# A change to a kernel

A Trainium2 kernel in Tile for eight cores. Each change is traced through the code before it is run; then its result is given, and at the end why.

## The inputs

From the reference program:

~~~python
kernel_name = 'mk_flamingo_gated_d1_seqx_r4_6d0349'
~~~

The reference program's inputs, by name, type and shape, before any split over the cores:

~~~text
x: bfloat16 [4, 512, 256]
ctx_1024: bfloat16 [4, 1024, 256]
g_xattn: bfloat16 [1]
g_ffn: bfloat16 [1]
L0_xattn_Wq: bfloat16 [256, 256]
L0_xattn_bq: bfloat16 [256]
L0_xattn_Wk: bfloat16 [256, 256]
L0_xattn_bk: bfloat16 [256]
L0_xattn_Wv: bfloat16 [256, 256]
L0_xattn_bv: bfloat16 [256]
L0_xattn_Wo: bfloat16 [256, 256]
L0_xattn_bo: bfloat16 [256]
L0_ffn_gate_w: bfloat16 [256, 8]
L0_ffn_gate_b: bfloat16 [8]
L0_ffn_sw1: bfloat16 [1, 256, 512]
L0_ffn_sb1: bfloat16 [1, 512]
L0_ffn_sw2: bfloat16 [1, 256, 256]
L0_ffn_sb2: bfloat16 [1, 256]
L0_ffn_rw1: bfloat16 [8, 256, 512]
L0_ffn_rb1: bfloat16 [8, 512]
L0_ffn_rw2: bfloat16 [8, 256, 256]
L0_ffn_rb2: bfloat16 [8, 256]
~~~

## The kernel

This version passes the check below.

~~~python
import numpy as np
import concourse.bass as bass
from concourse import mybir
from concourse.libnrt import (
    PhysicalAddress,
    get_dma_mask_from_physical,
    logical_to_physical_core_id,
)
BF = mybir.dt.bfloat16
FP = mybir.dt.float32
FR = mybir.dt.float32r
HF = mybir.dt.float16
AF = mybir.ActivationFunctionType
ALU = mybir.AluOpType
P = 128
NE = 9
def input_shard_spec():
    return {
        "x": (("core_a", "core_b"), "hbm", None),
        "ctx_1024": (("core_a", "core_b"), None, None),
    }
def kernel(tc, ins, outs):
    nc = tc.nc
    out = outs[0].rearrange("b s d -> (b s) d")
    with (
        tc.tile_pool(name="const", bufs=1) as cp,
        tc.tile_pool(name="work", bufs=2) as wp,
        tc.tile_pool(name="ptp", bufs=4) as ptp,
        tc.tile_pool(name="ps_o", bufs=1, space=bass.MemoryType.PSUM) as ps_o,
        tc.tile_pool(name="ps_w", bufs=3, space=bass.MemoryType.PSUM) as ps_w,
        tc.manual_schedule(),
    ):
        body(tc, nc, ins, out, cp, wp, ptp, ps_o, ps_w)
def body(tc, nc, ins, out, cp, wp, ptp, ps_o, ps_w):
    ps_s = None
    def bank(shape, dt=FP):
        return ps_w.tile(shape, dt, tag="w", name="w")
    def const(shape, dt, name):
        return cp.tile(shape, dt, name=name)
    row = lambda n: ins[n].rearrange("(a b) -> a b", a=1)
    half = lambda n: ins[n].rearrange("(c p) d -> p c d", p=P)
    x_sb = const([P, 2, 256], BF, "x_sb")
    wq = const([P, 2, 256], BF, "wq")
    wT = {n: const([P, 2, 256], BF, "wT_" + n) for n in ("Wk", "Wq", "Wv", "Wo")}
    ctxT = const([P, 2, 1024], BF, "ctxT")
    xs = ins["x"][0].rearrange("(h p) d -> p h d", p=P)
    ctx = ins["ctx_1024"][0]
    tload = nc.sync.dma_start_transpose
    nc.sync.dma_start(out=x_sb[:, 0, :], in_=xs[:, 0, :])
    nc.scalar.dma_start(out=wq[:], in_=half("L0_xattn_Wq"))
    tload(out=wT["Wk"][:], in_=ins["L0_xattn_Wk"][:, :])
    tload(out=ctxT[:, :, 0:256], in_=ctx[0:256, :])
    tload(out=wT["Wv"][:], in_=ins["L0_xattn_Wv"][:, :])
    tload(out=ctxT[:, :, 256:512], in_=ctx[256:512, :])
    tload(out=ctxT[:, :, 512:1024], in_=ctx[512:1024, :])
    nc.sync.dma_start(out=x_sb[:, 1, :], in_=xs[:, 1, :])
    tload(out=wT["Wo"][:], in_=ins["L0_xattn_Wo"][:, :])
    gts = const([P, 2], BF, "gts")
    nc.scalar.dma_start(out=gts[:, 0:1], in_=row("g_xattn").to_broadcast([P, 1]))
    nc.scalar.preload_act_table(AF.Exp)
    ident32 = const([P, P], FP, "ident32")
    ident = const([P, P], BF, "ident")
    identh = const([P, P], HF, "identh")
    hm8 = const([P, 8], FP, "hm8")
    hm = const([P, 4], FP, "hm")
    nc.gpsimd.memset(ident32[:], 1.0)
    nc.gpsimd.affine_select(out=ident32[:], in_=ident32[:], compare_op=ALU.is_equal, fill=0.0, base=0, pattern=[[-1, P]], channel_multiplier=1)
    idle = const([P, 512], BF, "idle")
    nc.vector.memset(idle[:], 0.0)
    brow = const([P, 4, 256], BF, "brow")
    nc.vector.memset(brow[:], 0.0)
    nc.gpsimd.dma_start(out=brow[0:1, 0, :], in_=row("L0_xattn_bq"))
    nc.gpsimd.dma_start(out=brow[0:1, 1, :], in_=row("L0_xattn_bv"))
    nc.gpsimd.memset(hm8[:], 1.0)
    nc.gpsimd.affine_select(out=hm8[:], in_=hm8[:], compare_op=ALU.is_ge, fill=0.0, base=0, pattern=[[-16, 8]], channel_multiplier=1)
    nc.gpsimd.affine_select(out=hm8[:], in_=hm8[:], compare_op=ALU.is_ge, fill=0.0, base=15, pattern=[[16, 8]], channel_multiplier=-1)
    mhalf = const([P, 1], FP, "mhalf")
    nc.vector.memset(mhalf[:], -0.5)
    ebase = const([P, 8], FP, "ebase")
    nc.vector.memset(ebase[:], float(np.e))
    nc.vector.tensor_copy(ident[:], ident32[:])
    nc.vector.tensor_copy(identh[:], ident32[:])
    V = const([P, 8, 16, 17], HF, "V")
    nc.vector.memset(V[:, :, :, 16:17], 1.0)
    b1_pad = const([P, 512], BF, "b1_pad")
    b2_pad = const([P, 256], BF, "b2_pad")
    nc.vector.memset(b1_pad[:], 0.0)
    nc.vector.memset(b2_pad[:], 0.0)
    one0 = lambda n: ident[:, 0:1].to_broadcast([P, n])
    one0h = lambda n: identh[:, 0:1].to_broadcast([P, n])
    b1r = const([P, NE, P], BF, "b1r")
    bot = const([P, 256], HF, "bot")
    cst = const([P, 256], FR, "cst")
    oneR = const([P, P], FR, "oneR")
    gatew = const([P, 2, 8], BF, "gatew")
    w1 = const([P, 2, NE, 512], BF, "w1")
    w2 = const([P, 2, NE, 256], BF, "w2")
    nc.sync.dma_start(out=brow[0:1, 2, :], in_=row("L0_xattn_bo"))
    nc.sync.dma_start(out=gts[:, 1:2], in_=row("g_ffn").to_broadcast([P, 1]))
    nc.sync.dma_start(out=brow[0:1, 3, 0:8], in_=row("L0_ffn_gate_b"))
    nc.sync.dma_start(out=gatew[:], in_=ins["L0_ffn_gate_w"].rearrange("(c p) e -> p c e", p=P))
    nc.sync.dma_start(out=b1_pad[0:8, :], in_=ins["L0_ffn_rb1"][:, :])
    nc.sync.dma_start(out=b1_pad[8:9, :], in_=ins["L0_ffn_sb1"][:, :])
    nc.sync.dma_start(out=b2_pad[0:8, :], in_=ins["L0_ffn_rb2"][:, :])
    nc.sync.dma_start(out=b2_pad[8:9, :], in_=ins["L0_ffn_sb2"][:, :])
    for c in range(2):
        nc.sync.dma_start(out=w1[:, c, 8, :], in_=ins["L0_ffn_sw1"][0][c * P:(c + 1) * P, :])
    for c in range(2):
        nc.sync.dma_start(out=w1[:, c, 0:8, :], in_=ins["L0_ffn_rw1"][:, c * P:(c + 1) * P, :].rearrange("e p f -> p e f"))
    for c in range(2):
        nc.sync.dma_start(out=w2[:, c, 8, :], in_=ins["L0_ffn_sw2"][0][c * P:(c + 1) * P, :])
        nc.sync.dma_start(out=w2[:, c, 0:8, :], in_=ins["L0_ffn_rw2"][:, c * P:(c + 1) * P, :].rearrange("e p f -> p e f"))
    def norm_a(src, safe=False):
        st = wp.tile([P, 6], FP, tag="st", name="st")
        mv = wp.tile([P, 2], FP, tag="mv", name="mv")
        ve = wp.tile([P, 1], FP, tag="ve", name="ve")
        rs = wp.tile([P, 1], FP, tag="rs", name="rs")
        nc.vector.bn_stats(st[:], src)
        nc.vector.bn_aggr(mv[:], st[:])
        nc.vector.tensor_scalar(ve[:], mv[:, 1:2], 1e-5, None, op0=ALU.add)
        if safe:
            nc.scalar.activation(rs[:], ve[:], AF.Sqrt)
            nc.vector.reciprocal(rs[:], rs[:])
        else:
            nc.gpsimd.tensor_tensor(rs[:], ve[:], mhalf[:], op=ALU.pow)
        return mv, rs
    def norm_b(src, dst, mr):
        nc.vector.tensor_scalar(dst, src, mr[0][:, 0:1], mr[1][:], op0=ALU.subtract, op1=ALU.mult)
    woR = wT["Wo"]
    KT = const([P, 2, 1024], HF, "KT")
    QX = const([P, 2, 4, P], HF, "QX")
    QX1 = const([P, 2, 8, P], HF, "QX1")
    xn = const([P, 2, 256], HF, "xn")
    xnT = const([P, 2, 2, P], HF, "xnT")
    def t_wq():
        pt = bank([P, 2, 256], BF)
        for o in range(2):
            for c in range(2):
                nc.tensor.transpose(pt[:, c, o * P:(o + 1) * P], wq[:, o, c * P:(c + 1) * P], ident[:])
        ac_copy(wT["Wq"][:], pt[:])
    Nx = {}
    def t_x(h):
        Nx[h] = norm_a(x_sb[:, h, :])
    def t_x1(h):
        norm_b(x_sb[:, h, :], xn[:, h, :], Nx[h])
    def t_x2(h):
        pt = bank([P, 2, P], HF)
        for c in range(2):
            nc.tensor.transpose(pt[:, c, :], xn[:, h, c * P:(c + 1) * P], identh[:])
        nc.vector.tensor_copy(xnT[:, h, :, :], pt[:])
    def proj_k(m, k0, k1, copy):
        n = (k1 - k0) * P
        pk = bank([P, n])
        for c in range(2):
            nc.tensor.matmul(pk[:], lhsT=wT["Wk"][:, c, m * P:(m + 1) * P], rhs=ctxT[:, c, k0 * P:k1 * P], start=c == 0, stop=c == 1)
        copy(KT[:, m, k0 * P:k1 * P], pk[:])
    Qp = {}
    def proj_q(m, hv, key=0):
        pq = Qp[m, hv, key] = bank([P, P])
        nc.tensor.matmul(pq[:], lhsT=brow[:, 0, m * P:(m + 1) * P], rhs=one0(P), start=True, stop=False)
        for c in range(2):
            nc.tensor.matmul(pq[:], lhsT=wT["Wq"][:, c, m * P:(m + 1) * P], rhs=xnT[:, hv, c, :], start=False, stop=c == 1)
    def expand_q(m, h0, h1, key=0):
        n = h1 - h0
        nc.vector.tensor_tensor(
            QX[:, m, h0:h1, :], Qp[m, 0, key][:].unsqueeze(1).to_broadcast([P, n, P]),
            hm[:, h0:h1].unsqueeze(2).to_broadcast([P, n, P]), op=ALU.mult)
    def expand_act(m, hs, key):
        for h in hs:
            nc.scalar.activation(QX[:, m, h, :], Qp[m, 0, key][:], AF.Copy, scale=hm[:, h:h + 1])
    def expand_q1(m):
        nc.vector.tensor_tensor(
            QX1[:, m, :, :], Qp[m, 1, 0][:].unsqueeze(1).to_broadcast([P, 8, P]),
            hm8[:].unsqueeze(2).to_broadcast([P, 8, P]), op=ALU.mult)
    def proj_v(kt):
        pv = bank([P, 256])
        for c in range(2):
            nc.tensor.matmul(pv[:], lhsT=ctxT[:, c, kt * P:(kt + 1) * P], rhs=wT["Wv"][:, c, :], start=c == 0, stop=c == 1)
        nc.vector.tensor_scalar(
            V[:, kt, :, 0:16], pv[:].rearrange("p (h d) -> p h d", d=16), tg[:, 0:1], None, op0=ALU.mult)
    def order(g):
        hv, r = divmod(g, 16)
        four, r = divmod(r, 8)
        m, i = divmod(r, 4)
        return hv, m, 4 * four + i
    Sb, Pb, Ob = {}, {}, {}
    def score(g):
        hv, m, kt = order(g)
        S = Sb[g] = ps_s.tile([P, 2, 4, P], FP, tag="S", name="S")
        for i in range(2):
            if 16 <= g <= 25:
                nc.tensor.matmul(S[:, i, :, :], lhsT=KT[:, m, kt * P:(kt + 1) * P], rhs=QX1[:, m, 4 * i:4 * i + 4, :], start=True, stop=True)
            else:
                r = slice(64 * i, 64 * i + 64)
                nc.tensor.matmul(S[:, i, :, :], lhsT=KT[r, m, kt * P:(kt + 1) * P], rhs=QX1[r, m, 4 * i:4 * i + 4, :] if hv else QX[r, m, :, :], start=True, stop=True, tile_position=(64 * i, 0))
    def expo(g):
        Pb[g] = ptp.tile([P, 8, P], BF, tag="pt", name="pt")
        nc.scalar.activation(Pb[g][:], Sb.pop(g)[:].rearrange("p a b q -> p (a b) q"), AF.Exp, scale=0.25)
    def pv(g):
        hv, m, kt = order(g)
        if g % 16 == 0:
            Ob[hv] = ps_o.tile([P, 16, 17], FP, tag="O", name="O")
        O, pt = Ob[hv], Pb.pop(g)
        for h in range(8):
            head = m * 8 + h
            nc.tensor.matmul(O[:, head, :], lhsT=pt[:, h, :], rhs=V[:, kt, head, :], start=g % 16 == 0 and h == 0, stop=kt == 7, skip_group_check=True)
    tg = const([P, 2], FP, "tg")
    D = [dict() for _ in range(2)]
    dv_copy = nc.vector.tensor_copy
    ac_copy = nc.scalar.copy
    b1c = const([P, 4, NE], FP, "b1c")
    bvB = const([P, 2, P], HF, "bvB")
    def bias_cols():
        pb = bank([P, 4, NE])
        for f in range(4):
            nc.tensor.matmul(pb[:, f, :], lhsT=b1_pad[:, f * P:(f + 1) * P], rhs=ident[:, 0:NE], start=True, stop=True)
        nc.vector.tensor_copy(b1c[:], pb[:])
        pv_ = bank([P, 2, P])
        for c in range(2):
            nc.tensor.matmul(pv_[:, c, :], lhsT=brow[:, 1, c * P:(c + 1) * P], rhs=one0(P), start=True, stop=True)
        nc.vector.tensor_scalar(bvB[:], pv_[:], tg[:, 0:1], None, op0=ALU.mult)
        nc.vector.tensor_scalar(bot[:], brow[:, 2, :], tg[:, 0:1], None, op0=ALU.mult)
    def out_bias():
        pc = bank([P, 256])
        nc.tensor.matmul(pc[:], lhsT=one0h(P), rhs=bot[:], start=True, stop=False)
        for c in range(2):
            nc.tensor.matmul(pc[:], lhsT=bvB[:, c, :], rhs=woR[:, c, :], start=False, stop=c == 1)
        nc.vector.tensor_copy(cst[:], pc[:])
        nc.vector.tensor_copy(oneR[:], ident32[:, 0:1].to_broadcast([P, P]))
    okt = const([P, 2, 16], BF, "okt")
    cnt = const([1, 1], mybir.dt.int32, "cnt")
    def check_a(hv):
        rc = D[hv]["rc"]
        lo = wp.tile([P, 16], BF, tag="lo", name="lo")
        hi = wp.tile([P, 16], BF, tag="hi", name="hi")
        nc.gpsimd.tensor_scalar(lo[:], rc[:], 1e-30, None, op0=ALU.is_ge)
        nc.gpsimd.tensor_scalar(hi[:], rc[:], 1e30, None, op0=ALU.is_le)
        nc.gpsimd.tensor_tensor(okt[:, hv, :], lo[:], hi[:], op=ALU.mult)
    def check_b():
        pk = bank([1, 32])
        nc.tensor.matmul(pk[:], lhsT=V[:, 0, 0, 16:17], rhs=okt[:].rearrange("p a h -> p (a h)"), start=True, stop=True)
        sm = wp.tile([1, 1], FP, tag="cn", name="cn")
        nc.vector.tensor_reduce(sm[:], pk[:], axis=mybir.AxisListType.X, op=ALU.add)
        nc.vector.tensor_copy(cnt[:], sm[:])
        nc.vector.tensor_scalar(pack[0:1, 512:513], sm[:], 4095.5, None, op0=ALU.is_lt)
    def out_a(hv):
        O = Ob[hv]
        rc = D[hv]["rc"] = wp.tile([P, 16], FP, tag="rc", name="rc")
        nc.vector.reciprocal(rc[:], O[:, :, 16])
        at = D[hv]["at"] = wp.tile([P, 16, 16], HF, tag="at", name="at")
        nc.vector.tensor_tensor(at[:], O[:, :, 0:16], rc[:].unsqueeze(2).to_broadcast([P, 16, 16]), op=ALU.mult)
    def out_b(hv, pa=None):
        pa = bank([P, 2, P], HF) if pa is None else pa
        for c in range(2):
            nc.tensor.transpose(pa[:, c, :], D[hv]["at"][:, 8 * c:8 * c + 8, :].rearrange("p h d -> p (h d)"), identh[:])
        aT = D[hv]["aT"] = wp.tile([P, 2, P], HF, tag="aT", name="aT")
        dv_copy(aT[:], pa[:])
    def out_c0(hv, po=None):
        po = D[hv]["po"] = bank([P, 256]) if po is None else po
        nc.tensor.matmul(po[:], lhsT=ident[:], rhs=x_sb[:, hv, :], start=True, stop=False)
        nc.tensor.matmul(po[:], lhsT=oneR[:], rhs=cst[:], start=False, stop=False)
    def out_c(hv):
        po = D[hv]["po"]
        for c in range(2):
            nc.tensor.matmul(po[:], lhsT=D[hv]["aT"][:, c, :], rhs=woR[:, c, :], start=False, stop=c == 1)
    def out_x(hv, copy):
        D[hv]["x1"] = wp.tile([P, 256], FP, tag="x1", name="x1")
        copy(D[hv]["x1"][:], D[hv]["po"][:])
    def out_n(hv, src="x1", safe=False):
        D[hv]["mr"] = norm_a(D[hv][src][:], safe)
    def out_c2(hv, src="x1"):
        xn2 = D[hv]["xn2"] = wp.tile([P, 256], FP, tag="xn2", name="xn2")
        norm_b(D[hv][src][:], xn2[:], D[hv]["mr"])
    def out_d(hv, names, copies, px=None):
        px = bank([P, 2, P]) if px is None else px
        for c in range(2):
            nc.tensor.transpose(px[:, c, :], D[hv]["xn2"][:, c * P:(c + 1) * P], ident32[:])
        for n, copy in zip(names, copies):
            D[hv][n] = wp.tile([P, 2, P], FR if n == "xR" else HF, tag=n, name=n)
            copy(D[hv][n][:], px[:])
    def gate_a(hv, safe=False, between=(), more=(), pre=None):
        xR = D[hv]["xR"]
        lg = bank([P, 8])
        nc.tensor.matmul(lg[:], lhsT=one0(P), rhs=brow[:, 3, 0:8], start=True, stop=False)
        for c in range(2):
            for f in between[2 * c:2 * c + 2]:
                f()
            nc.tensor.matmul(lg[:], lhsT=xR[:, c, :], rhs=gateR[:, c, :], start=False, stop=c == 1)
        if pre:
            pre()
        more = list(more)
        other = lambda: more.pop(0)() if more else None
        m8 = wp.tile([P, 8], FP, tag="m8", name="m8")
        nc.vector.max(m8[:], lg[:])
        other()
        ld = wp.tile([P, 8], FP, tag="ld", name="ld")
        nc.vector.tensor_scalar(ld[:], lg[:], m8[:, 0:1], None, op0=ALU.subtract)
        ex = wp.tile([P, 8], FP, tag="ex", name="ex")
        if safe:
            nc.scalar.activation(ex[:], ld[:], AF.Exp)
        elif hv:
            nc.scalar.activation(ex[:], ld[:], AF.Tanh, scale=0.5)
        else:
            nc.gpsimd.tensor_tensor(ex[:], ebase[:], ld[:], op=ALU.pow)
        mk = wp.tile([P, 8], FP, tag="mk", name="mk")
        ix = wp.tile([P, 8], mybir.dt.uint32, tag="ix", name="ix")
        nc.vector.max_index(ix[:], m8[:], lg[:])
        other()
        fx = wp.tile([P, 2], FP, tag="fx", name="fx")
        if hv and not safe:
            mj = wp.tile([P, 8], FP, tag="mj", name="mj")
            nc.gpsimd.tensor_copy(fx[:], ix[:, 0:2])
            nc.gpsimd.tensor_scalar(mk[:], iota8[:], fx[:, 0:1], None, op0=ALU.is_equal)
            nc.gpsimd.tensor_scalar(mj[:], iota8[:], fx[:, 1:2], None, op0=ALU.is_equal)
            nc.gpsimd.tensor_tensor(mk[:], mk[:], mj[:], op=ALU.add)
        else:
            nc.vector.tensor_copy(fx[:], ix[:, 0:2])
            nc.vector.tensor_scalar(mk[:], iota8[:], fx[:, 0:1], None, op0=ALU.is_equal)
            nc.vector.scalar_tensor_tensor(mk[:], iota8[:], fx[:, 1:2], mk[:], op0=ALU.is_equal, op1=ALU.add)
        while more:
            other()
        D[hv].update(ex=ex, mk=mk)
    def gate_b(hv, safe=False, more=()):
        ex, mk = D[hv]["ex"], D[hv]["mk"]
        more = list(more)
        other = lambda: more.pop(0)() if more else None
        if hv and not safe:
            de = wp.tile([P, 8], FP, tag="de", name="de")
            nc.vector.tensor_scalar(de[:], ex[:], -1.0, 1.0, op0=ALU.mult, op1=ALU.add)
            other()
            nc.vector.reciprocal(de[:], de[:])
            other()
            nc.vector.scalar_tensor_tensor(ex[:], ex[:], 1.0, de[:], op0=ALU.add, op1=ALU.mult)
            other()
        sm = wp.tile([P, 1], FP, tag="sm", name="sm")
        nc.vector.tensor_reduce(sm[:], ex[:], axis=mybir.AxisListType.X, op=ALU.add)
        other()
        rm = wp.tile([P, 1], FP, tag="rm", name="rm")
        nc.vector.reciprocal(rm[:], sm[:])
        other()
        cw = cws[hv]
        nc.vector.scalar_tensor_tensor(cw[:, 0:8], ex[:], rm[:], mk[:], op0=ALU.mult, op1=ALU.mult)
    def gate_c(hv, q):
        cw = cws[hv]
        if q == 0:
            D[hv]["cwB"] = wp.tile([P, 8, P], BF, tag="cwB", name="cwB")
        pb = bank([P, 4, P])
        for e in range(4):
            nc.tensor.matmul(pb[:, e, :], lhsT=cw[:, 4 * q + e:4 * q + e + 1].to_broadcast([P, P]), rhs=ident[:], start=True, stop=True)
        (ac_copy if hv else dv_copy)(D[hv]["cwB"][:, 4 * q:4 * q + 4, :], pb[:])
    def gate_d(hv):
        pw = bank([NE, P], BF)
        nc.tensor.transpose(pw[:], cws[hv][:], ident[:])
        nc.vector.tensor_copy(cwT[hv][0:NE, :], pw[:])
    cws = [const([P, NE], BF, "cw%d" % i) for i in range(2)]
    cwT = [const([P, P], BF, "cwT%d" % i) for i in range(2)]
    H = [const([P, NE, 2, P], BF, "H%d" % i) for i in range(2)]
    yo0 = const([P, 256], BF, "yo0")
    AB = {}
    def up_part(e, hv, lo, hi, bias):
        ab, x = AB[e, hv], D[hv]["xT"]
        if bias:
            nc.tensor.matmul(ab[:, lo:hi, :], lhsT=b1r[:, e, :], rhs=ident[:, lo:hi].unsqueeze(2).to_broadcast([P, hi - lo, P]), start=True, stop=False, skip_group_check=True)
        for f in range(lo, hi):
            for c in range(2):
                nc.tensor.matmul(ab[:, f, :], lhsT=w1[:, c, e, f * P:(f + 1) * P], rhs=x[:, c, :], start=not bias and c == 0, stop=c == 1, skip_group_check=True)
    def chunks(e, hv, ab):
        AB[e, hv] = ab
        return [lambda: up_part(e, hv, 0, 1, False), lambda: up_part(e, hv, 1, 2, False), lambda: up_part(e, hv, 2, 4, True)]
    def up_a(e, hv, ab=None, bias=True):
        AB[e, hv] = bank([P, 4, P]) if ab is None else ab
        up_part(e, hv, 0, 2, bias)
    def up_b(e, hv, bias=False):
        up_part(e, hv, 2, 4, bias)
    def up(e, hv, ab=None):
        AB[e, hv] = bank([P, 4, P]) if ab is None else ab
        up_part(e, hv, 0, 4, True)
    def act_0(e, hv):
        sg = D[hv]["sg", e] = wp.tile([P, 2, P], BF, tag="sg", name="sg")
        th = wp.tile([P, 2, P], BF, tag="th", name="th")
        nc.scalar.activation(th[:], AB[e, hv][:, 0:2, :], AF.Tanh, scale=0.5)
        nc.gpsimd.tensor_scalar(sg[:], th[:], 0.5, 0.5, op0=ALU.mult, op1=ALU.add)
    def act_1(e, hv):
        if e < 8:
            sg = D[hv]["sg", e]
            cb = D[hv]["cwB"][:, e:e + 1, :].to_broadcast([P, 2, P])
            nc.vector.tensor_tensor(sg[:], sg[:], cb, op=ALU.mult)
    def act_2(e, hv):
        ss = D[hv]["ss", e] = wp.tile([P, 2, P], BF, tag="ss", name="ss")
        nc.vector.tensor_tensor(ss[:], AB[e, hv][:, 0:2, :], D[hv]["sg", e][:], op=ALU.mult)
    def act_3(e, hv):
        value(e, hv, D[hv]["ss", e], False)
    def value(e, hv, by, biased):
        ab = AB.pop((e, hv))
        if biased:
            nc.vector.tensor_tensor(H[hv][:, e], ab[:, 2:4, :], by[:], op=ALU.mult)
        else:
            for f in range(2):
                nc.vector.scalar_tensor_tensor(H[hv][:, e, f, :], ab[:, 2 + f, :], b1c[:, 2 + f, e:e + 1], by[:, f, :], op0=ALU.add, op1=ALU.mult)
    def act_s(e, hv, n=2):
        ab = AB[e, hv]
        sg = D[hv]["sg", e] = wp.tile([P, 2, P], BF, tag="sgs", name="sg", bufs=9)
        if n == 0:
            nc.scalar.activation(sg[:], ab[:, 0:2, :], AF.Silu)
        for f in range(n):
            nc.scalar.activation(sg[:, f, :], ab[:, f, :], AF.Silu, bias=b1c[:, f, e:e + 1])
    def act_v(e, hv):
        sb = D[hv]["sb", e] = wp.tile([P, 2, P], BF, tag="sbs", name="sb", bufs=8)
        ac_copy(sb[:], AB.pop((e, hv))[:, 2:4, :])
    def act_hv(e, hv):
        nc.vector.tensor_tensor(H[hv][:, e], D[hv]["sb", e][:], D[hv]["sg", e][:], op=ALU.mult)
    def act_h(e, hv, biased=True):
        value(e, hv, D[hv]["sg", e], biased)
    def act_w(e, hv, eng=None):
        cb = D[hv]["cwB"][:, e:e + 1, :].to_broadcast([P, 2, P])
        (eng or nc.vector).tensor_tensor(H[hv][:, e], H[hv][:, e], cb, op=ALU.mult)
    def down(hv, es, last=False):
        y = D[hv]["y"]
        for e in es:
            for f in range(2):
                nc.tensor.matmul(y[:], lhsT=H[hv][:, e, f, :], rhs=w2[:, f, e, :], start=False, stop=last and e == es[-1] and f == 1)
    def down_start(hv):
        y = D[hv]["y"] = ps_o.tile([P, 256], FP, tag="O", name="y") if hv == 0 else bank([P, 256])
        nc.tensor.matmul(y[:], lhsT=cwT[hv][:], rhs=b2_pad[:], start=True, stop=False)
    def finish(hv, dst=None):
        dst = pack[:, 256 * hv:256 * hv + 256] if dst is None else dst
        nc.vector.scalar_tensor_tensor(dst, D[hv]["y"][:], tg[:, 1:2], D[hv]["x1"][:], op0=ALU.mult, op1=ALU.add)
    ps_cm = tc.tile_pool(name="ps_s", bufs=2, space=bass.MemoryType.PSUM)
    ps_s = ps_cm.__enter__()
    junk = ps_o.tile([P, 512], FP, tag="O", name="junk")
    for _ in range(5):
        nc.tensor.matmul(junk[:], lhsT=idle[:, 0:P], rhs=idle[:], start=True, stop=True)
    def keep_warm(n, k=1, t=None):
        t = bank([P, n]) if t is None else t
        for _ in range(k):
            nc.tensor.matmul(t[:, 0:n], lhsT=idle[:, 0:P], rhs=idle[:, 0:n], start=True, stop=True)
    t_x(0)
    nc.gpsimd.tensor_tensor(hm[:], hm8[:, 0:4], hm8[:, 4:8], op=ALU.add)
    t_wq()
    for _ in range(2):
        nc.tensor.matmul(junk[:], lhsT=idle[:, 0:P], rhs=idle[:], start=True, stop=True)
    t_x1(0)
    t_x2(0)
    proj_k(0, 0, 2, ac_copy)
    proj_q(0, 0)
    proj_q(0, 0, 1)
    expand_q(0, 0, 3)
    expand_act(0, (3,), 1)
    nc.scalar.activation(tg[:, 0:1], gts[:, 0:1], AF.Tanh)
    score(0)
    score(1)
    proj_k(0, 2, 4, dv_copy)
    proj_q(1, 0)
    proj_k(1, 0, 2, dv_copy)
    expand_q(1, 0, 4)
    gateR = const([P, 2, 8], FR, "gateR")
    iota8 = const([P, 8], FP, "iota8")
    for i in range(8):
        nc.gpsimd.memset(iota8[:, i:i + 1], float(i))
    nc.gpsimd.memset(b1r[:], 0.0)
    nc.sync.dma_start(out=b1r[0:4, 0:8, :], in_=ins["L0_ffn_rb1"].rearrange("e (f p) -> f e p", p=P))
    nc.sync.dma_start(out=b1r[0:4, 8, :], in_=ins["L0_ffn_sb1"][0].rearrange("(f p) -> f p", p=P))
    recv = [const([P, 8, 256], BF, "recv0"), const([P, 8, 514], BF, "recv1")]
    pack = const([P, 514], BF, "pack")
    nc.gpsimd.memset(recv[0][:], 0.0)
    nc.gpsimd.memset(pack[:, 512:514], 0.0)
    for hv in range(2):
        nc.gpsimd.memset(cwT[hv][:], 0.0)
        nc.gpsimd.memset(cws[hv][:, 8:9], 1.0)
    fill = {g: [] for g in range(33)}
    add = lambda g, f, *a, **k: fill[g].append(lambda: f(*a, **k))
    add(0, proj_v, 0)
    add(1, proj_v, 1)
    add(2, proj_k, 1, 2, 4, dv_copy)
    add(2, proj_v, 2)
    add(2, t_x, 1)
    add(4, nc.gpsimd.memset, recv[1][:], 0.0)
    add(3, proj_v, 3)
    add(4, proj_k, 0, 4, 6, dv_copy)
    add(4, t_x1, 1)
    add(5, proj_v, 4)
    add(6, proj_k, 0, 6, 8, dv_copy)
    add(6, t_x2, 1)
    add(7, proj_v, 5)
    add(8, proj_k, 1, 4, 6, dv_copy)
    add(9, proj_v, 6)
    add(10, proj_k, 1, 6, 8, dv_copy)
    add(11, proj_v, 7)
    add(11, proj_q, 0, 1)
    add(11, expand_q1, 0)
    add(12, proj_q, 1, 1)
    add(13, expand_q1, 1)
    add(11, lambda: nc.scalar.activation(tg[:, 1:2], gts[:, 1:2], AF.Tanh))
    add(14, bias_cols)
    add(15, out_bias)
    add(14, dv_copy, gateR[:], gatew[:])
    for g in range(12, 15):
        add(g, keep_warm, 256)
    add(16, out_a, 0)
    add(16, check_a, 0)
    add(17, out_c0, 0)
    add(17, out_b, 0)
    add(18, out_c, 0)
    add(18, out_x, 0, dv_copy)
    add(18, out_n, 0)
    add(20, out_c2, 0)
    add(21, out_d, 0, ("xR", "xT"), (dv_copy, dv_copy))
    add(22, gate_a, 0)
    add(23, up_a, 8, 0)
    add(24, up_b, 8, 0)
    add(24, gate_b, 0)
    add(25, act_0, 8, 0)
    add(25, up_a, 0, 0)
    add(25, up_b, 0, 0)
    add(25, act_2, 8, 0)
    add(25, act_3, 8, 0)
    add(25, gate_c, 0, 0)
    add(27, act_0, 0, 0)
    add(27, up_a, 1, 0, None, False)
    add(27, up_b, 1, 0, True)
    for f in (act_1, act_2, act_3):
        add(27, f, 0, 0)
    add(29, gate_c, 0, 1)
    add(29, gate_d, 0)
    late = {g: [] for g in range(32)}
    for g in range(31):
        late[g + 2 if g < 10 else 18 if g == 16 else g + 1].append(g)
    pair0 = 25
    for g in range(32):
        expo(g)
        if g < pair0:
            if g + 2 < min(32, pair0 + 1):
                score(g + 2)
            for k in late[g]:
                pv(k)
            for f in fill[g]:
                f()
        elif g % 2 and g < 31:
            score(g + 1)
            score(g + 2)
            for k in late[g] + [g]:
                pv(k)
            for f in fill[g - 1] * (g > pair0) + fill[g]:
                f()
    nc.scalar.preload_act_table(AF.Silu)
    ps_cm.__exit__(None, None, None)
    with tc.tile_pool(name="ps_t", bufs=4, space=bass.MemoryType.PSUM, reuse_waits="tile") as ps_t:
        def up_0(e, biased=True):
            up_a(e, 0, ps_t.tile([P, 4, P], FP, tag="t", name="t"), False)
            up_b(e, 0, biased)
        def up_1(e, ab=None, biased=False):
            up_a(e, 1, ps_t.tile([P, 4, P], FP, tag="t", name="t") if ab is None else ab, False)
            up_b(e, 1, biased)
            act_s(e, 1)
        def act_sv(e):
            act_s(e, 0)
            act_v(e, 0)
        def act_hw(e, eng=None):
            act_hv(e, 0)
            act_w(e, 0, eng)
        pv(30)
        up_0(2)
        pv(31)
        out_a(1)
        up_0(3, False)
        out_b(1, ps_t.tile([P, 2, P], HF, tag="t", name="pa"))
        act_sv(1)
        act_sv(2)
        out_c0(1, ps_t.tile([P, 256], FP, tag="t", name="po"))
        up_a(4, 0, bank([P, 4, P]), False)
        out_c(1)
        out_n(1, "po")
        up_b(4, 0, True)
        act_s(3, 0)
        out_x(1, ac_copy)
        act_sv(4)
        up_0(5)
        act_hw(1)
        act_hw(2, nc.gpsimd)
        out_c2(1, "po")
        act_h(3, 0, False)
        act_w(3, 0, nc.gpsimd)
        check_a(1)
        up_0(6)
        act_sv(5)
        down_start(0)
        down(0, [8, 0])
        out_d(1, ("xT", "xR"), (dv_copy, ac_copy))
        down(0, [1])
        up_0(7)
        def pre():
            act_sv(6)
            act_s(0, 1)
        gate_a(1, between=chunks(0, 1, ps_t.tile([P, 4, P], FP, tag="t", name="t")), pre=pre,
               more=[lambda: act_hv(4, 0), lambda: act_hv(5, 0)])
        for e in (4, 5):
            act_w(e, 0, nc.gpsimd)
        gate_b(1, more=[lambda: act_h(0, 1), lambda: act_hv(6, 0), lambda: act_w(6, 0)])
        up_1(1, None, True)
        act_sv(7)
        up_1(2, bank([P, 4, P]), True)
        act_h(1, 1)
        up_1(3, bank([P, 4, P]), True)
        act_h(2, 1)
        up_1(4)
        down(0, [2])
        gate_c(1, 0)
        act_h(3, 1)
        act_hv(7, 0)
        act_w(7, 0, nc.gpsimd)
        down(0, [3, 4])
        gate_c(1, 1)
        act_h(4, 1, False)
        gate_d(1)
        act_w(0, 1, nc.gpsimd)
        act_w(1, 1)
        down(0, [5, 6, 7], True)
        finish(0, yo0[:])
        up_1(5)
        act_w(2, 1, nc.gpsimd)
        check_b()
        up_1(6)
        act_h(5, 1, False)
        act_w(3, 1)
        down_start(1)
        up_1(7)
        act_w(4, 1, nc.gpsimd)
        act_h(6, 1, False)
        down(1, [0, 1, 2])
        act_w(5, 1)
        up_1(8)
        act_h(7, 1, False)
        act_w(6, 1, nc.gpsimd)
        act_w(7, 1)
        act_h(8, 1, False)
        down(1, [3, 4, 5, 7, 6, 8], True)
        ac_copy(pack[:, 0:256], yo0[:])
        inside = nc.values_load(cnt[0:1, 0:1], engines=[mybir.EngineType.PE, mybir.EngineType.Activation, mybir.EngineType.DVE], min_val=0, max_val=4096)
        finish(1)
        def again(hv):
            O = Ob[hv] = ps_o.tile([P, 16, 17], FP, tag="O", name="O")
            for head in range(16):
                m, b, h = head // 8, head // 4 % 2, head % 4
                r = slice(0, P) if hv else slice(64 * b, 64 * b + 64)
                q = QX1[:, m, head % 8, :] if hv else QX[r, m, h, :]
                mx = wp.tile([P, 2], FP, tag="mx", name="mx")
                S = []
                for i in range(2):
                    S.append(ps_t.tile([P, 512], FP, tag="t", name="S"))
                    nc.tensor.matmul(S[i][:], lhsT=q, rhs=KT[r, m, i * 512:(i + 1) * 512], start=True, stop=True, tile_position=(0 if hv else 64 * b, 0))
                    nc.vector.tensor_reduce(mx[:, i:i + 1], S[i][:], axis=mybir.AxisListType.X, op=ALU.max)
                nm = wp.tile([P, 1], FP, tag="nm", name="nm")
                nc.vector.tensor_scalar(nm[:], mx[:, 0:1], mx[:, 1:2], -0.25, op0=ALU.max, op1=ALU.mult)
                pq = wp.tile([P, 8, P], BF, tag="pq", name="pq")
                for i in range(2):
                    nc.scalar.activation(pq[:, 4 * i:4 * i + 4, :].rearrange("p k n -> p (k n)"), S[i][:], AF.Exp, bias=nm[:], scale=0.25)
                pp = bank([P, 8, P], BF)
                for k in range(8):
                    nc.tensor.transpose(pp[:, k, :], pq[:, k, :], ident[:])
                pT = wp.tile([P, 8, P], BF, tag="pT", name="pT")
                nc.vector.tensor_copy(pT[:], pp[:])
                for k in range(8):
                    nc.tensor.matmul(O[:, head, :], lhsT=pT[:, k, :], rhs=V[:, k, head, :], start=head == 0 and k == 0, stop=k == 7, skip_group_check=True)
            out_a(hv)
            out_b(hv)
            out_c0(hv)
            out_c(hv)
            out_x(hv, dv_copy)
            out_n(hv, safe=True)
            out_c2(hv)
            out_d(hv, ("xR", "xT"), (dv_copy, dv_copy))
            gate_a(hv, True)
            gate_b(hv, True)
            gate_c(hv, 0)
            gate_c(hv, 1)
            gate_d(hv)
            y = D[hv]["y"] = ps_o.tile([P, 256], FP, tag="O", name="y")
            nc.tensor.matmul(y[:], lhsT=cwT[hv][:], rhs=b2_pad[:], start=True, stop=False)
            for e in (8, 0, 1, 2, 3, 4, 5, 6, 7):
                up(e, hv)
                act_s(e, hv, 0)
                act_h(e, hv)
                if e < 8:
                    act_w(e, hv)
                down(hv, [e], e == 7)
            finish(hv)
        with tc.If(inside < 4096, preferred_fallthrough_block=False):
            for hv in range(2):
                again(hv)
    groups = [list(range(8))]
    with tc.collective(replica_groups=groups, shared_outs=[recv[0][:], recv[1][:]], sems=2) as cc:
        for arm in tc.SwitchCoreId([mybir.EngineType.Pool]):
            rank = arm.logical % 8
            base = arm.logical - rank
            root = logical_to_physical_core_id(base, arm.node_id_4)
            pa = PhysicalAddress.from_phys(root, node_id=arm.node_id_4)
            if not rank:
                cc.wait_entry_barrier(synchronizes=[recv[0][:], recv[1][:]])
            for i, src in enumerate((yo0, pack)):
                if rank:
                    cc.remote_dma(
                        recv[i][:, rank, :], src[:],
                        remote_sem=cc.sems[i], pid=pa.pnc, routing_id=pa.rid,
                        dma_engine_mask=get_dma_mask_from_physical(int(arm) % 128, root))
                else:
                    total = sum(
                        bin(get_dma_mask_from_physical(logical_to_physical_core_id(base + r, arm.node_id_4), root)).count("1")
                        for r in range(1, 8))
                    cc.wait_inc(cc.sems[i], total, acquire=[recv[i][:]])
    ov = out.rearrange("(r h p) d -> h p r d", r=8, h=2)
    nc.sync.dma_start(out=ov[0][:, 1:8, :], in_=recv[0][:, 1:8, :])
    for hv in range(2):
        nc.scalar.dma_start(out=ov[hv][:, 0, :], in_=pack[:, 256 * hv:256 * hv + 256])
    nc.sync.dma_start(out=ov[1][:, 1:8, :], in_=recv[1][:, 1:8, 256:512])
    redo = const([1, 1], mybir.dt.int32, "redo")
    rsum = const([1, 1], FP, "rsum")
    nc.vector.tensor_reduce(rsum[:], recv[1][0:1, 1:8, 512], axis=mybir.AxisListType.X, op=ALU.add)
    nc.vector.tensor_copy(redo[:], rsum[:])
    again0 = nc.values_load(redo[0:1, 0:1], engines=[mybir.EngineType.SP], min_val=0, max_val=7)
    with tc.If(again0 > 0):
        nc.sync.dma_start(out=ov[0][:, 1:8, :], in_=recv[1][:, 1:8, 0:256])
~~~

## The check

Each version is built for the chip and then run in the instruction-level simulator with its race detector on. The run must end, and the outputs must be finite and agree with the reference within bounds. A version can fail by a data race, a semaphore race, a deadlock, NaN or inf, wrong values, a read of memory that it has not written, or a refusal by the build. The simulator fills memory that was never written with NaN and refuses most reads of bytes that still belong to an earlier tile. Tile gives a tile its slot at its first write; tiles of one tag take their slots in the order in which the code first writes them, while other ready work may be reordered; a deadlock over slots is found when the kernel is built.

## Change 1, to the kernel above

~~~diff
--- before.py
+++ after.py
@@ -188,7 +188,7 @@
         hv, m, kt = order(g)
         S = Sb[g] = ps_s.tile([P, 2, 4, P], FP, tag="S", name="S")
         for i in range(2):
-            if 16 <= g <= 25:
+            if 16 <= g < 26:
                 nc.tensor.matmul(S[:, i, :, :], lhsT=KT[:, m, kt * P:(kt + 1) * P], rhs=QX1[:, m, 4 * i:4 * i + 4, :], start=True, stop=True)
             else:
                 r = slice(64 * i, 64 * i + 64)
@@ -470,32 +470,31 @@
     fill = {g: [] for g in range(33)}
     add = lambda g, f, *a, **k: fill[g].append(lambda: f(*a, **k))
     add(0, proj_v, 0)
-    add(1, proj_v, 1)
-    add(2, proj_k, 1, 2, 4, dv_copy)
-    add(2, proj_v, 2)
-    add(2, t_x, 1)
-    add(4, nc.gpsimd.memset, recv[1][:], 0.0)
-    add(3, proj_v, 3)
-    add(4, proj_k, 0, 4, 6, dv_copy)
-    add(4, t_x1, 1)
+    add(0, proj_v, 1)
+    add(1, proj_v, 2)
+    add(1, proj_v, 3)
+    add(1, t_x, 1)
+    add(3, proj_k, 1, 2, 4, dv_copy)
+    add(3, proj_k, 0, 4, 6, dv_copy)
+    add(3, t_x1, 1)
+    add(3, nc.gpsimd.memset, recv[1][:], 0.0)
+    add(5, proj_k, 0, 6, 8, dv_copy)
     add(5, proj_v, 4)
-    add(6, proj_k, 0, 6, 8, dv_copy)
-    add(6, t_x2, 1)
     add(7, proj_v, 5)
-    add(8, proj_k, 1, 4, 6, dv_copy)
-    add(9, proj_v, 6)
-    add(10, proj_k, 1, 6, 8, dv_copy)
-    add(11, proj_v, 7)
+    add(7, proj_v, 6)
+    add(7, t_x2, 1)
+    add(9, proj_k, 1, 4, 6, dv_copy)
+    add(9, proj_v, 7)
+    add(11, proj_k, 1, 6, 8, dv_copy)
     add(11, proj_q, 0, 1)
     add(11, expand_q1, 0)
-    add(12, proj_q, 1, 1)
+    add(13, proj_q, 1, 1)
     add(13, expand_q1, 1)
     add(11, lambda: nc.scalar.activation(tg[:, 1:2], gts[:, 1:2], AF.Tanh))
     add(14, bias_cols)
     add(15, out_bias)
     add(14, dv_copy, gateR[:], gatew[:])
-    for g in range(12, 15):
-        add(g, keep_warm, 256)
+    add(14, keep_warm, 256)
     add(16, out_a, 0)
     add(16, check_a, 0)
     add(17, out_c0, 0)
@@ -522,26 +521,26 @@
         add(27, f, 0, 0)
     add(29, gate_c, 0, 1)
     add(29, gate_d, 0)
+    paired = set(range(14)) | set(range(26, 30))
     late = {g: [] for g in range(32)}
-    for g in range(31):
-        late[g + 2 if g < 10 else 18 if g == 16 else g + 1].append(g)
-    pair0 = 25
+    for g in range(14, 24):
+        late[18 if g == 16 else g + 1].append(g)
     for g in range(32):
         expo(g)
-        if g < pair0:
-            if g + 2 < min(32, pair0 + 1):
-                score(g + 2)
-            for k in late[g]:
-                pv(k)
-            for f in fill[g]:
-                f()
-        elif g % 2 and g < 31:
-            score(g + 1)
-            score(g + 2)
-            for k in late[g] + [g]:
-                pv(k)
-            for f in fill[g - 1] * (g > pair0) + fill[g]:
-                f()
+        if g in paired and not g % 2:
+            fill[g + 1][:0] = fill[g]
+            continue
+        if g % 2 and (g in paired or g == 25):
+            scores, pvs = (g + 1, g + 2), (g - 1, g)
+        else:
+            scores, pvs = (g + 2,), late[g]
+        for k in scores:
+            if (k < 26 or g >= 25) and k < 32:
+                score(k)
+        for k in pvs:
+            pv(k)
+        for f in fill[g]:
+            f()
     nc.scalar.preload_act_table(AF.Silu)
     ps_cm.__exit__(None, None, None)
     with tc.tile_pool(name="ps_t", bufs=4, space=bass.MemoryType.PSUM, reuse_waits="tile") as ps_t:
~~~

### Trace

1. The diff, hunk by hunk.
 - `score`: `16 <= g <= 25` becomes `16 <= g < 26`.
 - Fill table: `proj_v` (tag "w", writes V), `proj_k` (tag "w", writes KT), `t_x`, `t_x1`, `t_x2`, `proj_q` and the `recv[1]` memset move to other trips; `keep_warm` goes from three trips to one.
 - `paired`, `late`: a new set of paired trips, and `late` is filled only from g = 14..23.
 - Main loop: even paired trips run `expo(g)`, hand their fills to g+1 and continue; odd ones issue two scores, two `pv`, then the fills.

2. The `score` condition. For integers, `<= 25` and `< 26` select the same g. The branch is unchanged, so this hunk does nothing.

3. Score and pv coverage. Before the loop come `score(0)` and `score(1)`.
 - Trips 1, 3, ..., 13 issue scores 2,3 up to 14,15.
 - Trips 14..23 issue 16..25. Trip 24 proposes 26, but `k < 26 or g >= 25` is false. Trip 25 issues 26,27; trip 27 issues 28,29; trip 29 issues 30,31. Trips 30 and 31 propose 32 and 33, rejected by `k < 32`.
 - pv: trips 1..13 give 0..13. `late[15]=[14]`, `late[16]=[15]`, `late[17]` is empty, `late[18]=[16,17]`, on to `late[24]=[23]`. Trip 25 gives 24,25, trip 27 gives 26,27, trip 29 gives 28,29, and `pv(30)`, `pv(31)` follow in the tail. Each index occurs once.

4. Slots of "S" (2) and "pt" (4). Do two scores in one trip lock up? At trip 1, `expo(0)` and `expo(1)` have been written before scores 2 and 3 claim the two S slots, so both earlier readers come first. At trip 13, expo 12 and 13 precede 14 and 15. For "pt", trip 3 holds Pb 2 and 3, with 0 and 1 already used by trip 1's pv. At trip 17, Pb 16 and 17 are live; trip 18 adds 18, then reads 16 and 17. No more than four are live, so the slots close.

5. Is KT written before each score? `order(g)` gives (m, kt).
 - Scores 2,3: m 0, kt 2,3, written by `proj_k(0, 2, 4)` before the loop.
 - Scores 4,5 (trip 3): m 1, kt 0,1, from `proj_k(1, 0, 2)` before the loop.
 - Scores 6,7 (trip 5): m 1, kt 2,3, from trip 3's fill.
 - Scores 8,9 (trip 7): m 0, kt 4,5, from trip 3. Scores 10,11 (trip 9): kt 6,7, from trip 5.
 - Scores 12,13 (trip 11): m 1, kt 4,5, from trip 9. Scores 14,15 (trip 13): kt 6,7, from trip 11.
 Every one is at least one odd trip early.

6. Is QX1 in place? `t_x(1)` is in trip 1, `t_x1` in trip 3, `t_x2` in trip 7, `proj_q(0, 1)` and `expand_q1(0)` in trip 11. Score 16 is issued at trip 14. `expand_q1(1)` is in trip 13, and score 20 (m 1) is issued at trip 18. The chain holds.

7. Is V written before each `pv`? `pv` has `rhs=V[:, kt, head, :]`, all 17 columns. The setup writes only `nc.vector.memset(V[:, :, :, 16:17], 1.0)`; columns 0:16 of a kt come from `proj_v(kt)` alone.
 - Trip 3: pv 2,3 use kt 2,3; `proj_v` 2 and 3 are in trip 1's fill, earlier.
 - Trips 5 and 7: kt 0..3, earlier.
 - Trip 9: kt 4,5; `proj_v(4)` is in trip 5 and `proj_v(5)` in trip 7.
 - Trip 11: kt 6,7; `proj_v(6)` is in trip 7 and `proj_v(7)` in trip 9.
 - Trip 1: pv 0,1 use kt 0,1, taken in the next step.

8. Trips 0 and 1 by hand. `fill[0]` holds `proj_v(0)` and `proj_v(1)`. Trip 0: `expo(0)`; 0 is in `paired` and even, so `fill[g + 1][:0] = fill[g]` and `continue`. Nothing in `fill[0]` runs here; `fill[1]` becomes proj_v 0, 1, 2, 3 and t_x(1).
 Trip 1: `expo(1)`; scores 2 and 3; then `for k in pvs: pv(k)` with (0, 1); only afterwards `for f in fill[g]: f()`. So `pv(0)` is written before `proj_v(0)`, and `pv(1)` before `proj_v(1)`.
 Does anything rescue this? No other line writes `V[:, 0, :, 0:16]`, and V sits in the `const` pool with `bufs=1`. Dependencies follow the traced accesses: the read at `pv(0)` has no earlier writer for those columns, and the later `proj_v(0)` write is ordered after that read. Moving the writer ahead would break that order.

9. Consequence. The matmuls of `pv(0)`, heads 0..7 of kt 0, read 16 columns per head that no instruction has written, in bytes the simulator fills with NaN. O would then carry NaN in columns 0:16. Column 16 stays finite, so `rc` and `check_a`, which look only at that column, would not trigger the redo path. The first event is the read itself. In the old loop `proj_v(0)` ran in trip 0 and `pv(0)` in trip 2.

10. Remaining places. `recv[1]` is still zeroed in the loop, far ahead of the collective. Dropping two `keep_warm` calls removes writes of junk banks that nobody reads. Fills 26 and 28 reach trips 27 and 29 ahead of those trips' own, as `fill[g - 1]` did; fill 24 runs once, at trip 24.

11. Weighing. The reordering of scores, KT and QX1 closes. The V order in trip 1 fails on every schedule, because the code itself places the reader before the only writer. The forecast is a read of never-written SBUF at `pv(0)`; if it were reported only by its effect, it would appear as NaN.

Verdict before the run: it reads memory that it has not written, or goes out of bounds (chance of passing: 3 in 100).

### Result

The version read memory that it had not written, or went out of bounds.

~~~text
concourse.bass_interp.WorkerFailure: Worker process crashed during simulation: 1 (exit code 1), 2 (exit code 1), 3 (exit code 1), 4 (exit code 1), 5 (exit code 1), 6 (exit code 1), 7 (exit code 1), 8 (exit code 1)
Worker 1 raised RuntimeError: Attempt to read data for sbuf tensor V_152 (id: 23) accessed memory that's partially uninitialized
(The other workers' errors are in this exception's `raised`, and on stderr.)
~~~

## Trying a fix

Step 8 found this fault: the message's partially uninitialized `V_152` (id 23) is `V`, whose ones column alone is written when trip 1 reads it. All 8 workers run the same loop. Running `proj_v` 0 and 1 directly before it supplies kt 0 and 1 and keeps every pair.

~~~diff
--- before.py
+++ after.py
@@ -470,6 +470,6 @@
     fill = {g: [] for g in range(33)}
     add = lambda g, f, *a, **k: fill[g].append(lambda: f(*a, **k))
-    add(0, proj_v, 0)
-    add(0, proj_v, 1)
+    proj_v(0)
+    proj_v(1)
     add(1, proj_v, 2)
     add(1, proj_v, 3)
~~~

Both writers now precede `pv(0)` and `pv(1)`; the V writers of kt 2 to 7 already run in earlier trips. `tg[:, 0:1]`, `wT["Wv"]` and `ctxT[:, :, 0:256]` are written before the new place. The two calls take tag "w" slots whose earlier readers are all traced before, so the 3 slots suffice. KT, QX1 and the "S" and "pt" slots close on recount. The remaining risk is a numerical or ordering fault that the first read hid. Chance of passing: 92 in 100.

The patched version passed the check.

The pass confirms that `V` is written before trip 1 reads it, and that no later fault was hidden in the simulator; the patched version was not run on a chip. The patch cures the fault. Every pair stays, but `proj_v` 0 and 1 leave the fill table, so TensorE now issues them before scores 2 and 3. They could instead run in trip 1 between its scores and its `pv` calls.

## Why change 1 failed

The rule is in the loop's code: within a trip every `pv(k)` is written before any fill, so a fill of the same trip comes too late for them. A V slice has to be written ahead of the first `pv` that reads it: by an earlier trip's fills, before the loop, or by a call placed in the trip before its `pv` calls. Before the change trip 0 ran its own fills, and `late` put `pv(0)` two trips later.

A chip would be harmed too: by the code the matmuls multiply by whatever the V bytes held, so attention output for heads 0..7 of the first query half (`hv` 0) would be wrong unless those bytes happened to hold the right values (not run).

The trace in hindsight. The forecast was right. Step 8 decided it, by running trips 0 and 1 by hand and finding `pv(0)` and `pv(1)` ahead of their only writers. Steps 3 and 4 hold on a recount: scores 2..31 once each after the two before the loop, pv 0..31 once each, and three "pt" tiles live at trip 18. The patched version's pass agrees with them. Step 9's account of NaN in O and a blind `check_a` describes later events that the failing run did not reach; it stopped at the read.

To carry over. When a change batches loop trips and carries one trip's fills into the next, run the first batched trip by hand: check that what its consumers read is written ahead of them in the code. Here the fills come last within a trip, so a fill comes too late for the scores and `pv` calls of its own trip.
